# Decoder layer with two attention stages and a routed low-rank feed-forward

A Trainium2 kernel in raw Bass, and a series of changes to it. Each change is traced through the code, then its result is given.

The kernel keeps eight row tiles in `acc` and runs self attention, 32 heads of biased attention over a context, and a routed low-rank feed-forward on them. Sync loads weights through `raw`; ACT writes the high part of each split operand, DVE or Pool the low remainder, and PE multiplies these in three passes into PSUM banks. The first group of two heads is written out in full, groups 1 to 14 run in a `Fori` loop on PE, ACT and DVE, and the last group is again separate. Buffers such as `qt`, `probs_t`, `bias_mask` and the four weight pieces in `w` are reused. Every order between engines comes from counting semaphores raised when instructions complete.

## The inputs

The reference program's inputs, by name, type and shape:

~~~text
x: float32 [8, 128, 512]
ctx_4096: float32 [8, 128, 512]
mask_BxSxS2_bk0: bool [8, 128, 128]
L0_attn_Wqkv: float32 [512, 384]
L0_attn_bqkv: float32 [384]
L0_attn_Wo: float32 [128, 512]
L0_attn_bo: float32 [512]
L0_xattn_position_bias: float32 [32, 128, 128]
L0_xattn_ln_weight: float32 [512]
L0_xattn_w_q: float32 [4096, 512]
L0_xattn_w_k: float32 [4096, 512]
L0_xattn_w_v: float32 [4096, 512]
L0_xattn_w_out: float32 [512, 4096]
L0_ffn_base_W: float32 [512, 512]
L0_ffn_router_W: float32 [8, 512]
L0_ffn_lora_A: float32 [8, 512, 16]
L0_ffn_lora_B: float32 [8, 16, 512]
~~~

## The kernel

This version passes the check below. Parts that the changes do not touch are left out, as marked.

~~~python
from contextlib import ExitStack
import concourse.bass as bass
from concourse import mybir
ALU = mybir.AluOpType
ACT = mybir.ActivationFunctionType
AX = mybir.AxisListType
F32 = mybir.dt.float32
F32R = mybir.dt.float32r
P = 128
B = 8
C = 512
KC = C // P
T = B * P
HEADS = 32
PAIR = 2
GROUPS = HEADS // PAIR
HALF = B // 2
BANK = 512
NE, NR = 8, 16
ROUTED = 256
QKV_COLS, OUT_COLS = slice(0, KC * 3 * P), slice(KC * 3 * P, KC * 3 * P + C)
PIECE = PAIR * C
QKA, WV, WO, QKB = range(4)
EPS = 1e-5
MASKED = -1e30
SCORE_SCALE = float(P) ** -0.5
LORA_SCALE = 32 / 16
def decoder_kernel(nc, x, ctx_t, mask, w_qkv, b_qkv, w_o, b_o, ln_w, pos_bias, weights, w_base, w_routed, w_lora_b, out):
    with ExitStack() as ctx:
        def sb(name, shape, dt=F32):
            return ctx.enter_context(nc.sbuf_tensor(name, shape, dt))
        def sem(name):
            return ctx.enter_context(nc.semaphore(name))
        acc = sb("acc", [P, B, C])
        rows = sb("rows", [P, B, C])
        xt = [sb("xt_hi", [P, KC, T], F32R), sb("xt_lo", [P, KC, T], F32R)]
        ct = [sb("ct_hi", [P, KC, T], F32R), sb("ct_lo", [P, KC, T], F32R)]
        raw = sb("raw", [P, 4, PIECE])
        w = [sb("w_hi", [P, 4, PIECE], F32R), sb("w_lo", [P, 4, PIECE], F32R)]
        raw_a = sb("raw_a", [P, KC * 3 * P + C])
        ot = [sb("ot_hi", [P, PAIR * T], F32R), sb("ot_lo", [P, PAIR * T], F32R)]
        qt = sb("qt", [P, T])
        kt = sb("kt", [P, T])
        v = sb("v", [P, B, PAIR * P])
        probs = sb("probs", [P, B, P])
        probs_t = sb("probs_t", [P, B, P])
        bias = sb("bias", [P, PAIR, P])
        bias_mask = sb("bias_mask", [P, B, P])
        mask_add = sb("mask_add", [P, B, P])
        mask_raw = sb("mask_raw", [P, B, P], mask.dtype)
        has_key = sb("has_key", [P, B])
        b_o_rows = bias_mask[:, 0:C // P, :].rearrange("p b n -> p (b n)")
        b_qkv_cols = sb("b_qkv_cols", [P, 3])
        ln_w_cols = sb("ln_w_cols", [P, KC])
        ident = sb("ident", [P, P])
        earlier = sb("earlier", [P, NE, NE])
        minus_half = sb("minus_half", [P, 2, HALF])
        stats = sb("stats", [P, B, 6])
        mean_var = sb("mean_var", [P, B, 2])
        spread = sb("spread", [P, 2, B])
        rstd = sb("rstd", [P, 2, B])
        rstd_rms = sb("rstd_rms", [P, B])
        neg_mean = sb("neg_mean", [P, B])
        gain = sb("gain", [P, B])
        offset = sb("offset", [P, B])
        shift = sb("shift", [P, B])
        neg_max = sb("neg_max", [P, B])
        sums = sb("sums", [P, B])
        inv = sb("inv", [P, B])
        row_scale = sb("row_scale", [P, B])
        logits = sb("logits", [P, B, NE])
        gates = sb("gates", [P, B, NE])
        beats, ties = (probs_t[:, n:n + 2, :].rearrange("p b (e j) -> p (b e) j", j=NE) for n in (0, 2))
        rank = sb("rank", [P, B, NE])
        top = sb("top", [P, B])
# ... lines 76 to 86 left out
        bank = [ctx.enter_context(nc.psum_tensor(f"bank{i}", [P, BANK], F32)) for i in range(8)]
        QK, SC, TO, VO = bank[0:2], bank[2:4], bank[4:6], bank[6:8]
        ROWS_T = SC + TO
        OWN_OUT = (SC + QK) * 2
        LAST_OUT = (SC + VO + QK) + SC
# ... lines 92 to 95 left out
        small_loaded = sem("small_loaded")
        mask_loaded = sem("mask_loaded")
        bias_loaded = sem("bias_loaded")
        ffn_loaded = sem("ffn_loaded")
# ... lines 100 to 161 left out
        def half(i):
            return slice(HALF * i, HALF * (i + 1))
        def cols(i, n=P):
            return slice(n * i, n * (i + 1))
        def tiles(bank_ap):
            return bank_ap[:, :].rearrange("p (b n) -> p b n", b=HALF)
        block = ctx.enter_context(nc.Block())
        @block.sync
        def _(sp):
# ... lines 171 to 177 left out
            sp.dma_start(ln_w_cols[:, :], ln_w).then_inc(small_loaded, 16)
            sp.dma_start(b_o_rows, b_o.partition_broadcast(P)).then_inc(small_loaded, 16)
            for c in range(KC):
                sp.dma_start(raw[:, c, :], ctx_t[:, c, :]).then_inc(raw_loaded[c], 16)
            sp.dma_start(mask_raw[:, :, :], mask).then_inc(mask_loaded, 16)
            sp.dma_start(bias[:, :, :], pos_bias[0]).then_inc(bias_loaded, 16)
            def load(piece, g):
                sp.dma_start(raw[:, piece, :], weights[g, piece]).then_inc(raw_loaded[piece], 16)
# ... lines 186 to 188 left out
            for piece in (QKA, WV):
                sp.wait_ge(w_lo_ready[piece], 1)
                load(piece, 1)
            def refill(g, last=False):
                sp.wait_ge(w_lo_ready[QKB], g + 1)
                load(QKB, g + 1)
# ... lines 195 to 202 left out
            with sp.Fori(0, GROUPS - 2) as g:
                refill(g)
            refill(GROUPS - 2, last=True)
            n = 0
            for src, width in ((w_base, KC * C), (w_routed, KC * ROUTED), (w_lora_b, C)):
# ... lines 208 to 214 left out
        def _(pool):
            step = [0]
            def chained(ins):
                step[0] += 1
                ins.then_inc(const_step, 1)
                pool.wait_ge(const_step, step[0])
            chained(pool.memset(ident[:, :], 0.0))
            pool.affine_select(out=ident[:, :], in_=ident[:, :], compare_op=ALU.not_equal, fill=1.0, base=0,
                               pattern=[[-1, P]], channel_multiplier=1).then_inc(ident_ready, 1)
            chained(pool.memset(earlier[:, :, :], 1.0))
            pool.affine_select(out=earlier[:, :, :], in_=earlier[:, :, :], compare_op=ALU.is_gt, fill=0.0, base=0,
                               pattern=[[1, NE], [-1, NE]], channel_multiplier=0).then_inc(consts_ready, 1)
            chained(pool.memset(minus_half[:, :, :], -0.5))
            rstd_steps = [0]
            def rstd_chained(ins):
                rstd_steps[0] += 1
                ins.then_inc(rstd_step, 1)
                pool.wait_ge(rstd_step, rstd_steps[0])
            def root(layer, i):
                h, n = half(i), 2 if layer == 1 else 1
                pool.wait_ge(spread_ready, 2 * layer + i + 1)
                ins = pool.tensor_tensor(rstd[:, 0:n, h], spread[:, 0:n, h], minus_half[:, 0:n, :], ALU.pow)
                if layer == 1:
                    rstd_chained(ins)
                    ins = pool.tensor_tensor(rstd_rms[:, h], rstd[:, 0, h], rstd[:, 1, h], ALU.mult)
                if layer:
                    scale = rstd_rms if layer == 1 else rstd[:, 0, :]
                    rstd_chained(ins)
                    ins = pool.tensor_tensor(shift[:, h], neg_mean[:, h], scale[:, h], ALU.mult)
                ins.then_inc(rstd_ready, 1)
            root(0, 0)
            root(0, 1)
            pool.wait_ge(w_o_hi_ready, 1)
            pool.tensor_tensor(ot[1][:, OUT_COLS], raw_a[:, OUT_COLS], ot[0][:, OUT_COLS].bitcast(F32),
                               ALU.subtract).then_inc(w_o_lo_ready, 1)
            for c in range(KC):
                pool.wait_ge(ct_hi_ready, c + 1)
                pool.tensor_tensor(ct[1][:, c, :], raw[:, c, :], ct[0][:, c, :].bitcast(F32),
                                   ALU.subtract).then_inc(ct_lo_ready, 1)
            pool.wait_ge(mask_ready, 1)
            root(1, 0)
            root(1, 1)
            def add_mask(g):
                pool.wait_ge(bias_loaded, 16 * (g + 1))
                for j in range(PAIR):
                    pool.wait_ge(scores_biased, 2 * (PAIR * g + j + 1))
                    pool.tensor_tensor(bias_mask[:, :, :], mask_add[:, :, :],
                                       bias[:, j, :].unsqueeze(1).to_broadcast([P, B, P]),
                                       ALU.add).then_inc(bias_mask_ready, 1)
            with pool.Fori(0, GROUPS) as g:
                add_mask(g)
            pool.wait_ge(ffn_hi_ready, 1)
            pool.tensor_tensor(ffn[1][:, 0:ffn_cols], ffn_raw[:, :], ffn[0][:, 0:ffn_cols].bitcast(F32),
                               ALU.subtract).then_inc(ffn_lo_ready, 1)
            root(2, 0)
            root(2, 1)
        @block.tensor
        def _(pe):
            def three_pass(out_ap, pairs, start=True, stop=True):
                n = len(pairs) * 3
                k = 0
                for lhs, rhs in pairs:
                    for a, b in ((0, 0), (0, 1), (1, 0)):
                        ins = pe.matmul(out_ap, lhs[a], rhs[b], start=start and k == 0, stop=stop and k == n - 1)
                        k += 1
                return ins
            def turn_rows(layer, i):
                if i == 0 and layer:
                    pe.wait_ge(out_added, (0, B, B * (GROUPS + 1))[layer])
                pe.wait_ge(rows_ready, 2 * layer + i + 1)
                for c in range(KC):
                    n = KC * i + c
                    if n >= len(ROWS_T):
                        pe.wait_ge(xt_lo_ready, 2 * KC * layer + n - len(ROWS_T) + 1)
                    for t in range(HALF):
                        ins = pe.transpose(ROWS_T[n % len(ROWS_T)][:, cols(t)],
                                           rows[:, HALF * i + t, cols(c)], ident[:, :])
                    ins.then_inc(rows_t_done, 1)
            def scores(s, i):
                for t in range(HALF):
                    b = HALF * i + t
                    ins = pe.matmul(SC[i][:, cols(t)], qt[:, cols(b)], kt[:, cols(b)], start=True, stop=True)
                ins.then_inc(scores_done, 1)
            def turn_probs(s, halves=(0, 1), banks=TO):
                for i in halves:
                    pe.wait_ge(probs_ready, 2 * s + i + 1)
                    for t in range(HALF):
                        ins = pe.transpose(banks[i][:, cols(t)], probs[:, HALF * i + t, :], ident[:, :])
                    ins.then_inc(probs_turned, 1)
            def weigh_values(s, values, halves=(0, 1)):
                for i in halves:
                    pe.wait_ge((probs_t0_copied, probs_t1_copied)[i], s + 1)
                    for t in range(HALF):
                        b = HALF * i + t
                        ins = pe.matmul(TO[i][:, cols(t)], values(b), probs_t[:, b, :], start=True, stop=True)
                    ins.then_inc(pv_done, 1)
            def project_qk(g, j, steps=range(4), done=0):
                piece = (QKA, QKB)[j]
                pe.wait_ge(w_lo_ready[piece], g + 1)
                for k in steps:
                    part, i = k // 2, k % 2
                    if done >= 2 or j or not isinstance(g, int) or g:
                        pe.wait_ge(qk_copied, 4 * (PAIR * g + j) + done - 1)
                    three_pass(QK[i][:, :],
                               [([s[:, piece, cols(KC * part + c)] for s in w],
                                 [s[:, c, cols(i, BANK)] for s in (xt, ct)[part]])
                                for c in range(KC)]).then_inc(qk_done, 1)
                    done += 1
            def project_v(g, some=range(B), first=False):
                pe.wait_ge(w_lo_ready[WV], g + 1)
                for b in some:
                    if b >= 2:
                        pe.wait_ge(v_copied, B * g + b - 1)
                    elif first:
                        pe.wait_ge(values_copied, b + 1)
                    else:
                        pe.wait_ge(out_added, B * g)
                    three_pass(VO[b % 2][:, 0:PAIR * P],
                               [([s[:, c, cols(b)] for s in ct], [s[:, WV, cols(c, PAIR * P)] for s in w])
                                for c in range(KC)]).then_inc(v_done, 1)
# ... lines 335 to 345 left out
            def head_scores(h):
                pe.wait_ge(qk_copied, 4 * h + 4)
                for i in range(2):
                    pe.wait_ge(scores_biased, 2 * h + i + 1)
                    scores(h + 1, i)
            def turn_head_probs(h):
                pe.wait_ge(ot_lo_ready, 2 * (h + 1))
                turn_probs(h + 1)
            def weigh_head_values(g, j):
                pe.wait_ge(v_copied, B * (g + 1))
                weigh_values(PAIR * g + j + 1, lambda b: v[:, b, cols(j)])
            def group(g, last=False):
                project_qk(g, 0)
                turn_head_probs(PAIR * g - 1)
# ... lines 360 to 373 left out
            def last_out():
                g = GROUPS - 1
                def part(b, j):
                    return three_pass(LAST_OUT[b][:, :],
                                      [([s[:, cols(j * B + b)] for s in ot], [s[:, WO, cols(j, C)] for s in w])],
                                      start=(j == 0), stop=(j == 1))
                pe.wait_ge(qk_copied, 4 * HEADS)
                turn_probs(HEADS, banks=QK)
                pe.wait_ge(w_lo_ready[WO], GROUPS)
                pe.wait_ge(ot_lo_ready, 2 * HEADS)
                pe.wait_ge(scores_biased, 2 * HEADS + 2)
                part(0, 0)
                part(1, 0)
# ... lines 387 to 391 left out
                part(5, 0)
                pe.wait_ge(ot_lo_ready, 2 * HEADS + 2)
                for b in range(B):
                    if b >= 6:
# ... lines 396 to 398 left out
            def follow_rows(out_ap, lhs, layer, i):
                for c in range(KC):
                    pe.wait_ge(xt_lo_ready, 2 * KC * layer + KC * i + c + 1)
                    ins = three_pass(out_ap, [(lhs(c), [s[:, c, cols(i, BANK)] for s in xt])],
                                     start=(c == 0), stop=(c == KC - 1))
                return ins
            def project_qkv(i, parts=(0, 1, 2)):
                for part in parts:
                    n = 3 * i + part
                    if n >= 2:
                        pe.wait_ge(qkv_copied, n - 1)
                    follow_rows(QK[n % 2][:, :], lambda c: [s[:, c, cols(part)] for s in w_qkv_s],
                                0, i).then_inc(qkv_done, 1)
            def turn_values(i):
                pe.wait_ge(qkv_copied, 3 * (i + 1))
                for t in range(HALF):
                    ins = pe.transpose(VO[i][:, cols(t)], vt_a[:, cols(HALF * i + t)], ident[:, :])
                ins.then_inc(values_turned, 1)
            def own_values(i):
                pe.wait_ge(values_copied, i + 1)
                weigh_values(0, lambda b: vt_tiles[:, cols(b)], (i,))
            def own_out(i):
                pe.wait_ge(ot_lo_ready, i + 1)
                pe.wait_ge(w_o_lo_ready, 1)
                for b in range(HALF * i, HALF * (i + 1)):
                    if i:
                        pe.wait_ge(out_added, b - HALF + 1)
                    elif b >= len(SC):
                        pe.wait_ge(qk_copied, b - len(SC) + 1)
                    three_pass(OWN_OUT[b][:, :], [([s[:, cols(b)] for s in ot], w_o_s)]).then_inc(out_done, 1)
            pe.wait_ge(ident_ready, 1)
            turn_rows(0, 0)
            pe.wait_ge(w_qkv_lo_ready, 1)
            project_qkv(0)
            turn_rows(0, 1)
            turn_values(0)
            project_qkv(1, (0,))
            pe.wait_ge(xt_lo_ready, 2 * KC)
            scores(0, 0)
            project_qkv(1, (1, 2))
            pe.wait_ge(qkv_copied, 5)
            scores(0, 1)
            turn_values(1)
            turn_probs(0, (0,))
            pe.wait_ge(ct_lo_ready, KC)
            pe.wait_ge(qkv_copied, 6)
            project_qk(0, 0, (2,), 0)
            own_values(0)
            project_qk(0, 0, (3,), 1)
            turn_probs(0, (1,))
            own_out(0)
            project_v(0, (0,), first=True)
            own_values(1)
            project_v(0, (1,), first=True)
            own_out(1)
            project_v(0, range(2, B))
            turn_rows(1, 0)
            turn_rows(1, 1)
            for i in range(2):
                pe.wait_ge(qk_copied, i + 1)
                follow_rows(QK[i][:, :], lambda c: [s[:, QKA, cols(c)] for s in w], 1, i).then_inc(qk_done, 1)
            project_qk(0, 1, (0,), 0)
            head_scores(0)
            project_qk(0, 1, (1, 2, 3), 1)
            turn_head_probs(0)
            weigh_head_values(0, 0)
            head_scores(1)
            with pe.Fori(1, GROUPS - 1) as g:
                group(g)
            group(GROUPS - 1, last=True)
            last_out()
            base_banks = QK + SC
            def routed(i):
                pe.wait_ge(xt_lo_ready, 2 * KC * 2 + KC * (i + 1))
                for t in range(HALF):
                    b = HALF * i + t
                    three_pass(VO[t // 2][:, cols(t % 2, ROUTED)],
                               [([s[:, c, cols(b)] for s in xt], [s[:, c, :] for s in routed_s])
                                for c in range(KC)]).then_inc(routed_done, 1)
# ... lines 478 to 487 left out
            def turn_mids(i):
                pe.wait_ge(mid_ready, i + 1)
                for t in range(HALF):
                    ins = pe.transpose(TO[i][:, cols(t)], probs[:, HALF * i + t, :], ident[:, :])
                ins.then_inc(mid_turned, 1)
            def lora(i):
                pe.wait_ge(mid_lo_ready, i + 1)
                for t in range(HALF):
                    b = HALF * i + t
                    three_pass(base_banks[t][:, :], [([s[:, cols(b)] for s in ot], lora_b_s)],
                               start=False).then_inc(ffn_done, 1)
            turn_rows(2, 0)
            pe.wait_ge(ffn_lo_ready, 1)
            routed(0)
            base(0, (0, 1))
            turn_rows(2, 1)
            base(0, (2, 3))
            turn_mids(0)
# ... lines 506 to 512 left out
        def _(act):
            def split_rows(layer, i):
                for c in range(KC):
                    n = KC * i + c
                    act.wait_ge(rows_t_done, 2 * KC * layer + n + 1)
                    to, of = xt[0][:, c, cols(i, BANK)], ROWS_T[n % len(ROWS_T)][:, :]
                    scale = ln_w_cols[:, c:c + 1] if layer == 1 else 1.0
                    act.activation(to, of, ACT.Copy, scale=scale).then_inc(xt_hi_ready, 1)
# ... lines 521 to 527 left out
            def normalise_last(i):
                act.wait_ge(rstd_ready, 4 + i + 1)
                for b in range(HALF * i, HALF * (i + 1)):
                    ins = act.activation(rows[:, b, :], acc[:, b, :], ACT.Identity, scale=rstd[:, 0, b:b + 1],
                                         bias=shift[:, b:b + 1])
                ins.then_inc(rows_ready, 1)
            def exponentials(s, i):
                act.wait_ge(max_ready, 2 * s + i + 1)
                for t in range(HALF):
                    b = HALF * i + t
                    ins = act.activation(probs[:, b, :], probs[:, b, :], ACT.Exp, bias=neg_max[:, b:b + 1],
                                         accum_out=sums[:, b:b + 1])
                ins.then_inc(exp_done, 1)
            def copy_probs_t(s, banks=TO):
                act.wait_ge(probs_turned, 2 * s + 1)
                act.copy(probs_t[:, half(0), :], tiles(banks[0])).then_inc(probs_t0_copied, 1)
            def split_out(s, j, halves=(0, 1)):
                for i in halves:
                    act.wait_ge(pv_done, 2 * s + i + 1)
                    act.copy(ot[0][:, cols(2 * j + i, BANK)], TO[i][:, :]).then_inc(ot_hi_ready, 1)
            def split_weights(piece, g):
                act.wait_ge(raw_loaded[piece], 16 * (g + 2))
                act.copy(w[0][:, piece, :], raw[:, piece, :]).then_inc(w_hi_ready[piece], 1)
            def copy_qk(g, j, k, done=None):
                n = 4 * (PAIR * g + j) + (k if done is None else done)
                act.wait_ge(qk_done, n + 1)
                act.copy((qt, kt)[k // 2][:, cols(k % 2, BANK)], QK[k % 2][:, :]).then_inc(qk_copied, 1)
            def copy_v(g, b):
                act.wait_ge(v_done, B * g + b + 1)
                act.copy(v[:, b, :], VO[b % 2][:, 0:PAIR * P]).then_inc(v_copied, 1)
            def group(g, last=False):
                exponentials(PAIR * g, 0)
                copy_qk(g, 0, 0)
                exponentials(PAIR * g, 1)
                copy_qk(g, 0, 1)
                act.wait_ge(qk_done, 8 * g)
                split_weights(QKB, g)
                copy_qk(g, 0, 2)
                copy_qk(g, 0, 3)
                copy_probs_t(PAIR * g)
                split_out(PAIR * g, 1)
                copy_v(g, 0)
                exponentials(PAIR * g + 1, 0)
                copy_v(g, 1)
                copy_v(g, 2)
                exponentials(PAIR * g + 1, 1)
                for b in range(3, B):
                    copy_v(g, b)
                copy_probs_t(PAIR * g + 1)
                if not last:
                    act.wait_ge(qk_done, 8 * g + 4)
                    split_weights(QKA, g + 1)
                    act.wait_ge(v_done, B * (g + 1))
                    split_weights(WV, g + 1)
                if last:
                    for k in range(4):
                        copy_qk(g, 1, k)
                    exponentials(HEADS, 0)
                    exponentials(HEADS, 1)
                    act.wait_ge(ffn_loaded, 48)
                    act.copy(ffn[0][:, 0:ffn_cols], ffn_raw[:, :]).then_inc(ffn_hi_ready, 1)
                act.wait_ge(out_done, B * (g + 1))
                split_weights(WO, g)
                if not last:
                    for k in range(4):
                        copy_qk(g, 1, k)
                split_out(PAIR * g + 1, 0)
            def copy_qkv(i, part):
                act.wait_ge(qkv_done, 3 * i + part + 1)
                act.activation((qt, kt, vt_a)[part][:, cols(i, BANK)], QK[(3 * i + part) % 2][:, :], ACT.Identity,
                               bias=b_qkv_cols[:, part:part + 1]).then_inc(qkv_copied, 1)
            def split_context(c):
                act.wait_ge(raw_loaded[c], 16)
                act.copy(ct[0][:, c, :], raw[:, c, :]).then_inc(ct_hi_ready, 1)
# ... lines 602 to 616 left out
            exponentials(0, 0)
            split_weights(QKA, 0)
            copy_qkv(1, 1)
            split_weights(WV, 0)
            copy_qkv(1, 2)
            copy_probs_t(0)
            exponentials(0, 1)
            copy_qk(0, 0, 2, 0)
            split_out(0, 0, (0,))
            copy_qk(0, 0, 3, 1)
            copy_v(0, 0)
            split_out(0, 0, (1,))
            copy_v(0, 1)
            split_weights(WO, 0)
            copy_v(0, 2)
            normalise(0)
            copy_v(0, 3)
            normalise(1)
            normalise(2)
            copy_v(0, 4)
            normalise(3)
            for b in range(5, B):
                copy_v(0, b)
            split_rows(1, 0)
            split_rows(1, 1)
            split_weights(QKB, 0)
            act.wait_ge(v_done, B)
            split_weights(WV, 1)
            copy_qk(0, 0, 0, 2)
            copy_qk(0, 0, 1, 3)
            act.wait_ge(qk_done, 4)
            split_weights(QKA, 1)
            exponentials(1, 0)
            exponentials(1, 1)
            for k in range(4):
                copy_qk(0, 1, k)
            copy_probs_t(1)
            split_out(1, 0)
            with act.Fori(1, GROUPS - 1) as g:
                group(g)
            group(GROUPS - 1, last=True)
            copy_probs_t(HEADS, QK)
            split_out(HEADS, 1)
            act.wait_ge(ffn_lo_ready, 1)
            normalise_last(0)
            split_rows(2, 0)
            normalise_last(1)
            split_rows(2, 1)
            for i in range(2):
                act.wait_ge(logits_ready, i + 1)
                act.activation(gates[:, half(i), :], logits[:, half(i), :], ACT.Exp).then_inc(gates_exp, 1)
                act.wait_ge(mid_turned, i + 1)
                act.copy(ot[0][:, cols(i, BANK)], TO[i][:, :]).then_inc(mid_hi_ready, 1)
        @block.vector
        def _(dve):
            def add_out(n, b, banks=None):
                dve.wait_ge(out_done, B * n + b + 1)
                dve.tensor_tensor(acc[:, b, :], (banks or VO * HALF)[b][:, :], acc[:, b, :], ALU.add).then_inc(out_added, 1)
            def row_stats(layer, b):
                if layer == 0:
                    dve.wait_ge(x_loaded[b], 16)
                else:
                    dve.wait_ge(out_added, (0, 0, B * GROUPS)[layer] + b + 1)
                dve.bn_stats(stats[:, b, :], acc[:, b, :]).then_inc(stats_step, 1)
            spread_steps = [0]
            def spread_chained(ins):
                spread_steps[0] += 1
                ins.then_inc(spread_step, 1)
                dve.wait_ge(spread_step, spread_steps[0])
            def spreads(layer, i):
                h = half(i)
                var = mean_var[:, h, 1]
                dve.wait_ge(stats_step, B * layer + HALF * (i + 1))
                for b in range(HALF * i, HALF * (i + 1)):
                    ins = dve.bn_aggr(mean_var[:, b, :], stats[:, b, :])
                spread_chained(ins)
                dve.tensor_scalar(neg_mean[:, h], mean_var[:, h, 0], -1.0, None, ALU.mult)
                ins = dve.tensor_scalar(spread[:, 0, h], var, EPS, None, ALU.add)
                if layer == 1:
                    spread_chained(ins)
                    spread_chained(dve.reciprocal(spread[:, 1, h], spread[:, 0, h]))
                    spread_chained(dve.tensor_tensor(spread[:, 1, h], spread[:, 1, h], var, ALU.mult))
                    ins = dve.tensor_scalar(spread[:, 1, h], spread[:, 1, h], EPS, None, ALU.add)
                ins.then_inc(spread_ready, 1)
            def normalise(i):
                dve.wait_ge(rstd_ready, i + 1)
                for b in range(HALF * i, HALF * (i + 1)):
                    ins = dve.tensor_scalar(rows[:, b, :], acc[:, b, :], mean_var[:, b, 0:1], rstd[:, 0, b:b + 1],
                                            ALU.subtract, ALU.mult)
                ins.then_inc(rows_ready, 1)
            def normalise_both():
                dve.wait_ge(rstd_ready, 4)
                for b in range(HALF, B):
                    ins = dve.tensor_scalar(rows[:, b, :], acc[:, b, :], rstd_rms[:, b:b + 1], shift[:, b:b + 1],
                                            ALU.mult, ALU.add)
                ins.then_inc(rows_ready, 1)
            def add_normalised(i):
                h = half(i)
                dve.wait_ge(rstd_ready, 2 + i + 1)
                dve.tensor_scalar(gain[:, h], rstd[:, 0, h], 1.0, None, ALU.add)
                dve.tensor_tensor(offset[:, h], neg_mean[:, h], rstd[:, 0, h], ALU.mult).then_inc(norm_step, 1)
                dve.wait_ge(norm_step, i + 1)
                dve.wait_ge(rows_ready, 2 + i + 1)
                for b in range(HALF * i, HALF * (i + 1)):
                    ins = dve.tensor_scalar(acc[:, b, :], acc[:, b, :], gain[:, b:b + 1], offset[:, b:b + 1],
                                            ALU.mult, ALU.add)
                ins.then_inc(residual_added, 1)
            def split_rows(layer, i):
                for c in range(KC):
                    n = KC * i + c
                    dve.wait_ge(xt_hi_ready, 2 * KC * layer + n + 1)
                    of, hi = ROWS_T[n % len(ROWS_T)][:, :], xt[0][:, c, cols(i, BANK)].bitcast(F32)
                    to = xt[1][:, c, cols(i, BANK)]
                    if layer == 1:
                        ins = dve.scalar_tensor_tensor(out=to, in0=of, scalar=ln_w_cols[:, c:c + 1], in1=hi,
                                                       op0=ALU.mult, op1=ALU.subtract)
                    else:
                        ins = dve.tensor_tensor(to, of, hi, ALU.subtract)
                    ins.then_inc(xt_lo_ready, 1)
            def take_scores(s, i, add=True):
                dve.wait_ge(scores_done, 2 * s + i + 1)
                if add:
                    if i == 0:
                        dve.wait_ge(bias_mask_ready, s)
                    ins = dve.tensor_tensor(probs[:, half(i), :], tiles(SC[i]), bias_mask[:, half(i), :], ALU.add)
                else:
                    ins = dve.tensor_scalar(probs[:, half(i), :], tiles(SC[i]), SCORE_SCALE, None, ALU.mult)
                ins.then_inc(scores_biased, 1)
            def maxima(s, i):
                dve.wait_ge(scores_biased, 2 * s + i + 1)
                dve.tensor_reduce(neg_max[:, half(i)], probs[:, half(i), :], AX.X, ALU.max,
                                  negate=True).then_inc(max_ready, 1)
            def normalise_probs(s, i, masked=True):
                dve.wait_ge(exp_done, 2 * s + i + 1)
                dve.reciprocal(inv[:, half(i)], sums[:, half(i)]).then_inc(inv_ready, 1)
                dve.wait_ge(inv_ready, 2 * s + i + 1)
                scale = inv
                if masked:
                    dve.tensor_tensor(row_scale[:, half(i)], inv[:, half(i)], has_key[:, half(i)],
                                      ALU.mult).then_inc(scale_ready, 1)
                    dve.wait_ge(scale_ready, 2 * s - 2 + i + 1)
                    scale = row_scale
                dve.tensor_tensor(probs[:, half(i), :], probs[:, half(i), :],
                                  scale[:, half(i)].unsqueeze(2).to_broadcast([P, HALF, P]),
                                  ALU.mult).then_inc(probs_ready, 1)
            def copy_probs_t(s, banks=TO):
                dve.wait_ge(probs_turned, 2 * s + 2)
                dve.tensor_copy(probs_t[:, half(1), :], tiles(banks[1])).then_inc(probs_t1_copied, 1)
            def split_out(s, j, halves=(0, 1)):
                for i in halves:
                    dve.wait_ge(ot_hi_ready, 2 * s + i + 1)
                    c = cols(2 * j + i, BANK)
                    dve.tensor_tensor(ot[1][:, c], TO[i][:, :], ot[0][:, c].bitcast(F32),
                                      ALU.subtract).then_inc(ot_lo_ready, 1)
            def split_weights(piece, g):
                dve.wait_ge(w_hi_ready[piece], g + 1)
                dve.tensor_tensor(w[1][:, piece, :], raw[:, piece, :], w[0][:, piece, :].bitcast(F32),
                                  ALU.subtract).then_inc(w_lo_ready[piece], 1)
            def group(g, last=False):
                normalise_probs(PAIR * g, 0)
                normalise_probs(PAIR * g, 1)
                split_weights(QKB, g)
                copy_probs_t(PAIR * g)
                for i in range(2):
                    take_scores(PAIR * g + 1, i)
                for i in range(2):
                    maxima(PAIR * g + 1, i)
                split_out(PAIR * g, 1)
                for i in range(2):
                    normalise_probs(PAIR * g + 1, i)
                copy_probs_t(PAIR * g + 1)
                if last:
                    for i in range(2):
                        take_scores(HEADS, i)
                    for i in range(2):
                        maxima(HEADS, i)
                for b in range(B):
                    if b in (2, 5):
                        if last:
                            normalise_probs(HEADS, b // 4)
                        else:
                            split_weights((QKA, WV)[b // 4], g + 1)
                    add_out(g, b)
                split_weights(WO, g)
                split_out(PAIR * g + 1, 0)
                if not last:
                    for i in range(2):
                        take_scores(PAIR * g + 2, i)
                    for i in range(2):
                        maxima(PAIR * g + 2, i)
            for b in range(HALF):
                row_stats(0, b)
            spreads(0, 0)
            normalise(0)
            dve.wait_ge(w_qkv_hi_ready, 1)
            dve.tensor_tensor(ot[1][:, QKV_COLS], raw_a[:, QKV_COLS], ot[0][:, QKV_COLS].bitcast(F32),
                              ALU.subtract).then_inc(w_qkv_lo_ready, 1)
            split_rows(0, 0)
            for b in range(HALF, B):
                row_stats(0, b)
            spreads(0, 1)
            normalise(1)
            split_rows(0, 1)
            def copy_values(i):
                dve.wait_ge(values_turned, i + 1)
                dve.tensor_copy(vt_tiles[:, cols(i, BANK)], VO[i][:, :]).then_inc(values_copied, 1)
            def add_b_o(i):
                if i == 0:
                    dve.wait_ge(small_loaded, 48)
                for b in range(HALF * i, HALF * (i + 1)):
                    dve.tensor_tensor(acc[:, b, :], acc[:, b, :], b_o_rows, ALU.add).then_inc(bo_added, 1)
            take_scores(0, 0, add=False)
            maxima(0, 0)
            copy_values(0)
            add_b_o(0)
            normalise_probs(0, 0, masked=False)
            add_b_o(1)
            split_weights(QKA, 0)
            take_scores(0, 1, add=False)
            maxima(0, 1)
            copy_values(1)
            split_weights(WV, 0)
            normalise_probs(0, 1, masked=False)
            split_out(0, 0, (0,))
            dve.wait_ge(mask_loaded, 16)
            dve.tensor_scalar(mask_add[:, :, :], mask_raw[:, :, :], -1.0, -MASKED, ALU.add,
                              ALU.mult).then_inc(mask_ready, 1)
            copy_probs_t(0)
            dve.wait_ge(bo_added, B)
            for b in range(HALF):
                add_out(0, b, OWN_OUT)
            split_out(0, 0, (1,))
            for b in range(HALF):
                row_stats(1, b)
            spreads(1, 0)
            for b in range(HALF, B):
                add_out(0, b, OWN_OUT)
            for b in range(HALF, B):
                row_stats(1, b)
            spreads(1, 1)
            add_normalised(0)
            normalise_both()
            add_normalised(1)
            split_rows(1, 0)
            split_rows(1, 1)
            split_weights(QKB, 0)
            dve.tensor_reduce(has_key[:, :], mask_raw[:, :, :], AX.X, ALU.max).then_inc(mask_step, 1)
            for i in range(2):
                take_scores(1, i)
            for i in range(2):
                maxima(1, i)
            split_weights(WV, 1)
            dve.wait_ge(mask_step, 1)
            for i in range(2):
                normalise_probs(1, i)
            split_weights(QKA, 1)
            copy_probs_t(1)
            split_out(1, 0)
            for i in range(2):
                take_scores(2, i)
            for i in range(2):
                maxima(2, i)
            split_weights(WO, 0)
            dve.wait_ge(residual_added, 2)
            with dve.Fori(1, GROUPS - 1) as g:
                group(g)
            group(GROUPS - 1, last=True)
            copy_probs_t(HEADS, QK)
            split_out(HEADS, 1)
            for b in range(HALF):
                add_out(GROUPS, b, LAST_OUT)
            for b in range(HALF):
                row_stats(2, b)
            spreads(2, 0)
            for b in range(HALF, B):
# ... lines 892 to 898 left out
            def chained(ins):
                steps[0] += 1
                ins.then_inc(route_step, 1)
                dve.wait_ge(route_step, steps[0])
            def route(i):
# ... lines 904 to 920 left out
                chained(dve.tensor_tensor(ties4, others, own, ALU.is_equal))
                chained(dve.tensor_tensor(ties4, ties4, before, ALU.mult))
                chained(dve.tensor_tensor(beats[:, :, :], beats[:, :, :], ties[:, :, :], ALU.add))
                chained(dve.tensor_reduce(rank[:, h, :].rearrange("p t e -> p (t e)"), beats[:, :, :], AX.X, ALU.add))
                chained(dve.scalar_tensor_tensor(out=logits[:, h, :], in0=rank[:, h, :], scalar=1.5,
                                                 in1=gates[:, h, :], op0=ALU.is_lt, op1=ALU.mult))
                chained(dve.tensor_reduce(top_sum[:, h], logits[:, h, :], AX.X, ALU.add))
                chained(dve.reciprocal(top[:, h], top_sum[:, h]))
# ... lines 929 to 937 left out
            def split_mid(i):
                dve.wait_ge(mid_hi_ready, i + 1)
                dve.tensor_tensor(ot[1][:, cols(i, BANK)], TO[i][:, :], ot[0][:, cols(i, BANK)].bitcast(F32),
                                  ALU.subtract).then_inc(mid_lo_ready, 1)
            def results(i):
                for t in range(HALF):
                    b = HALF * i + t
                    dve.wait_ge(ffn_done, b + 1)
                    dve.tensor_tensor(acc[:, b, :], (QK + SC)[t][:, :], acc[:, b, :], ALU.add).then_inc(result_ready, 1)
            dve.wait_ge(consts_ready, 1)
            route(0)
# ... lines 949 to 953 left out
def kernel(x, ctx_4096, mask_BxSxS2_bk0, L0_attn_Wqkv, L0_attn_bqkv, L0_attn_Wo, L0_attn_bo,
# ... lines 955 to 959 left out
    def chunked(a):
        a = np.asarray(a)
        return a.reshape(KC, P, a.shape[1]).transpose(1, 0, 2).reshape(P, KC * a.shape[1])
# ... lines 963 to 990 left out
    for name, a in arrays.items():
        a = np.ascontiguousarray(a)
        sent[f"in_{name}"] = a
        args.append(nc.dram_tensor(f"in_{name}", a.shape, mybir.dt.from_np(a.dtype), kind="ExternalInput").ap())
    args.append(nc.dram_tensor("out_rows", (P, B, C), F32, kind="ExternalOutput").ap())
# ... lines 996 to 999 left out
~~~

## The check

Each version is built for the chip and then run in the instruction-level simulator with its race detector on. The run must end, and the outputs must be finite and agree with the reference within bounds. A version can fail by a data race (a PSUM bank conflict among them), a semaphore race, a deadlock, NaN or inf, wrong values, a read of memory that it has not written, or a refusal by the build. The simulator fills memory that was never written with NaN and refuses most reads of bytes that still belong to an earlier tile.

## Change 1, to the kernel above

~~~diff
--- before.py
+++ after.py
@@ -251,9 +251,9 @@
                 pool.wait_ge(ct_hi_ready, c + 1)
                 pool.tensor_tensor(ct[1][:, c, :], raw[:, c, :], ct[0][:, c, :].bitcast(F32),
                                    ALU.subtract).then_inc(ct_lo_ready, 1)
-            pool.wait_ge(mask_ready, 1)
             root(1, 0)
             root(1, 1)
+            pool.wait_ge(mask_ready, 1)
             def add_mask(g):
                 pool.wait_ge(bias_loaded, 16 * (g + 1))
                 for j in range(PAIR):
@@ -452,9 +452,8 @@
             project_v(0, (1,), first=True)
             own_out(1)
             project_v(0, range(2, B))
-            turn_rows(1, 0)
-            turn_rows(1, 1)
             for i in range(2):
+                turn_rows(1, i)
                 pe.wait_ge(qk_copied, i + 1)
                 follow_rows(QK[i][:, :], lambda c: [s[:, QKA, cols(c)] for s in w], 1, i).then_inc(qk_done, 1)
             project_qk(0, 1, (0,), 0)
@@ -573,10 +572,11 @@
                 exponentials(PAIR * g + 1, 1)
                 for b in range(3, B):
                     copy_v(g, b)
+                    if b == 5 and not last:
+                        act.wait_ge(qk_done, 8 * g + 4)
+                        split_weights(QKA, g + 1)
                 copy_probs_t(PAIR * g + 1)
                 if not last:
-                    act.wait_ge(qk_done, 8 * g + 4)
-                    split_weights(QKA, g + 1)
                     act.wait_ge(v_done, B * (g + 1))
                     split_weights(WV, g + 1)
                 if last:
@@ -784,6 +784,8 @@
                 split_out(PAIR * g, 1)
                 for i in range(2):
                     normalise_probs(PAIR * g + 1, i)
+                if not last:
+                    split_weights(QKA, g + 1)
                 copy_probs_t(PAIR * g + 1)
                 if last:
                     for i in range(2):
@@ -791,12 +793,11 @@
                     for i in range(2):
                         maxima(HEADS, i)
                 for b in range(B):
-                    if b in (2, 5):
-                        if last:
-                            normalise_probs(HEADS, b // 4)
-                        else:
-                            split_weights((QKA, WV)[b // 4], g + 1)
+                    if last and b in (2, 5):
+                        normalise_probs(HEADS, b // 4)
                     add_out(g, b)
+                if not last:
+                    split_weights(WV, g + 1)
                 split_weights(WO, g)
                 split_out(PAIR * g + 1, 0)
                 if not last:
@@ -830,7 +831,6 @@
             copy_values(0)
             add_b_o(0)
             normalise_probs(0, 0, masked=False)
-            add_b_o(1)
             split_weights(QKA, 0)
             take_scores(0, 1, add=False)
             maxima(0, 1)
@@ -838,17 +838,16 @@
             split_weights(WV, 0)
             normalise_probs(0, 1, masked=False)
             split_out(0, 0, (0,))
-            dve.wait_ge(mask_loaded, 16)
-            dve.tensor_scalar(mask_add[:, :, :], mask_raw[:, :, :], -1.0, -MASKED, ALU.add,
-                              ALU.mult).then_inc(mask_ready, 1)
             copy_probs_t(0)
-            dve.wait_ge(bo_added, B)
+            dve.wait_ge(bo_added, HALF)
             for b in range(HALF):
                 add_out(0, b, OWN_OUT)
+            add_b_o(1)
             split_out(0, 0, (1,))
             for b in range(HALF):
                 row_stats(1, b)
             spreads(1, 0)
+            dve.wait_ge(bo_added, B)
             for b in range(HALF, B):
                 add_out(0, b, OWN_OUT)
             for b in range(HALF, B):
@@ -856,9 +855,11 @@
             spreads(1, 1)
             add_normalised(0)
             normalise_both()
-            add_normalised(1)
             split_rows(1, 0)
             split_rows(1, 1)
+            dve.wait_ge(mask_loaded, 16)
+            dve.tensor_scalar(mask_add[:, :, :], mask_raw[:, :, :], -1.0, -MASKED, ALU.add,
+                              ALU.mult).then_inc(mask_ready, 1)
             split_weights(QKB, 0)
             dve.tensor_reduce(has_key[:, :], mask_raw[:, :, :], AX.X, ALU.max).then_inc(mask_step, 1)
             for i in range(2):
@@ -870,6 +871,7 @@
             for i in range(2):
                 normalise_probs(1, i)
             split_weights(QKA, 1)
+            add_normalised(1)
             copy_probs_t(1)
             split_out(1, 0)
             for i in range(2):
~~~

The change reorders first-layer work (turn_rows, add_b_o(1), the mask_add write, add_normalised(1)) and, in group, moves split_weights(QKA, g + 1) earlier and DVE's WV split later. Two things are to be checked: whether add_b_o(1) finishes reading b_o_rows before add_mask overwrites bias_mask, and whether the QKA split overwrites w only after project_qk(g, 0) has read it, without a circular wait.

`add_b_o(1)` issues four adds that read `b_o_rows`, a view of `bias_mask[:, 0:4, :]`; each raises `bo_added`. DVE then meets `dve.wait_ge(bo_added, B)`, which 4 + 4 increments satisfy only once all eight adds have completed. The `mask_add` write that raises `mask_ready` is issued behind that wait, and Pool waits for `mask_ready` before `add_mask`, so the reads come first. Ahead of that write, `add_normalised(0)` and `normalise_both()` need `rstd_ready` 3 and 4; Pool's two roots post these before Pool waits for `mask_ready`.

`project_qk(g, 0)` brings `qk_done` to 8g + 4. ACT waits for that count before it writes `w[0]`, and DVE writes `w[1]` behind `w_hi_ready[QKA]`. `copy_qk(g, 0, 3)`, earlier on ACT, needs the same count, so this wait adds no dependence.

DVE's split needs ACT past `copy_v(g, 5)`. `project_v` waits for `w_lo_ready[WV]` g + 1 and `out_added` 8g, both posted before this group, and for ACT's own `v_copied`. ACT's `exponentials(PAIR * g + 1, 1)` needs maxima that DVE issues above the split. No circle closes.

Verdict: it passes the check.

Result: the version passed the check.

## Change 2, on top of change 1

~~~diff
--- before.py
+++ after.py
@@ -646,9 +646,11 @@
             copy_qk(0, 0, 1, 3)
             act.wait_ge(qk_done, 4)
             split_weights(QKA, 1)
+            act.wait_ge(scores_done, 4)
+            copy_qk(0, 1, 0)
             exponentials(1, 0)
             exponentials(1, 1)
-            for k in range(4):
+            for k in range(1, 4):
                 copy_qk(0, 1, k)
             copy_probs_t(1)
             split_out(1, 0)
@@ -847,7 +849,6 @@
             for b in range(HALF):
                 row_stats(1, b)
             spreads(1, 0)
-            dve.wait_ge(bo_added, B)
             for b in range(HALF, B):
                 add_out(0, b, OWN_OUT)
             for b in range(HALF, B):
~~~

The change removes the DVE wait for bo_added to reach B, and moves copy_qk(0, 1, 0) before exponentials(1, 0) behind a wait on scores_done. Two things are to be checked: whether the remaining waits order the acc writes of add_b_o(1) before add_out reads rows HALF to B, and whether scores_done at 4 covers every matmul reading the qt half that copy_qk overwrites.

Between `add_b_o(1)` and the `add_out` of row 4, DVE issues `split_out(0, 0, (1,))`, four `bn_stats` and `spreads(1, 0)`. The first wait in `spreads` is `stats_step` at 8 + 4 = 12, which needs `bn_stats` instructions queued behind all four bias adds. The Trainium skill's page "VectorE: DVE Perf Modes" says that a semaphore or one intervening DVE op removes a stale same-engine read; here both stand in between. `out_done` 5 also depends on `own_out(1)`, which waits for `ot_lo_ready` 2 from that `split_out`. Rows 4 to 7 of `acc` hold the bias when they are read. The `mask_add` write that lets Pool's `add_mask` overwrite `b_o_rows` stands behind the same `stats_step` wait.

`copy_qk(0, 1, 0)` writes `qt[:, 0:512]`. `scores(0, 0)` and `scores(0, 1)` bring `scores_done` to 2. `head_scores(0)` runs `scores(1, 0)`, which reads those columns and posts 3, then `scores(1, 1)`, which posts 4. Matmuls complete in program order, so 4 covers every reader. PE needs `qk_copied` 4, `w_lo_ready[QKB]` 1 and `scores_biased` 2 for this; ACT's share of that stands above its wait. The copy's own `qk_done` 5 is posted before `head_scores(0)`.

Verdict: it passes the check.

Result: the version passed the check.

## Change 3, to the kernel above

~~~diff
--- before.py
+++ after.py
@@ -49,7 +49,7 @@
         mask_add = sb("mask_add", [P, B, P])
         mask_raw = sb("mask_raw", [P, B, P], mask.dtype)
         has_key = sb("has_key", [P, B])
-        b_o_rows = bias_mask[:, 0:C // P, :].rearrange("p b n -> p (b n)")
+        b_o_rows = probs_t[:, 0:C // P, :].rearrange("p b n -> p (b n)")
         b_qkv_cols = sb("b_qkv_cols", [P, 3])
         ln_w_cols = sb("ln_w_cols", [P, KC])
         ident = sb("ident", [P, P])
~~~

The change makes b_o_rows a view of the first half of probs_t instead of the first half of bias_mask. Two things are to be checked: whether both add_b_o calls finish reading b_o_rows before copy_probs_t(0) on ACT writes that half of probs_t, and whether every other writer of those bytes, beats and ties included, is ordered after the b_o load and its last reader.

`b_o_rows` is here `probs_t[:, 0:4, :]`, and ACT's `copy_probs_t(0)` writes `probs_t[:, half(0), :]`, the same bytes. That copy waits for `probs_turned` 1, posted by PE's `turn_probs(0, (0,))`, which waits for `probs_ready` 1, posted by DVE's `normalise_probs(0, 0, masked=False)`. DVE issues `add_b_o(0)` above that call, so the chain covers its four reads. It issues `add_b_o(1)` below the call, so the chain ends before the four adds for rows 4 to 7.

Those adds raise `bo_added`, but `dve.wait_ge(bo_added, B)` holds DVE, not ACT. Between `exponentials(0, 0)` and the copy, ACT's waits are for `raw_loaded` and `qkv_done`.

The other writers are ordered. `add_b_o(0)` waits for `small_loaded` 48 ahead of `normalise_probs`, so the load lands before ACT's write. DVE's `copy_probs_t` writes `half(1)`, other bytes. `beats` and `ties` lie in tiles 0 to 3 but are written on DVE in `route`, after all heads.

The ACT write to `probs_t` is therefore unordered against DVE's reads in `add_b_o(1)`, up to the one for row 7: a data race.

Verdict: it fails with a data race.

Result: the version failed with a data race.

~~~text
RaceCondition: Single-core race (core 0)
WRITE(probs_t) without proper synchronization with prior op READ(probs_t) which is DVE instruction #50, but this WRITE is only synchronized with DVE instructions through #46.
Prior Instruction I-2345 : DVE TensorTensor out=[dt.float32@acc_set+3584:[[4096, 128], [1, 512]]] in=[dt.float32@acc_set+3584:[[4096, 128], [1, 512]], dt.float32@probs_t_set:[[1024, 128], [1, 512]]] op=AluOpType.add  update:S[bo_added]++1
Current Instruction I-1904 : ACT TensorCopy wait:S[probs_turned]>=1 out=[dt.float32@probs_t_set:[[1024, 128], [1, 512]]] in=[dt.float32@bank4_set:[[512, 128], [1, 512]]]  update:S[probs_t0_copied]++1
~~~

## Change 4, to the kernel above

~~~diff
--- before.py
+++ after.py
@@ -646,9 +646,11 @@
             copy_qk(0, 0, 1, 3)
             act.wait_ge(qk_done, 4)
             split_weights(QKA, 1)
+            act.wait_ge(scores_done, 4)
+            copy_qk(0, 1, 0)
             exponentials(1, 0)
             exponentials(1, 1)
-            for k in range(4):
+            for k in range(1, 4):
                 copy_qk(0, 1, k)
             copy_probs_t(1)
             split_out(1, 0)
~~~

The change moves copy_qk(0, 1, 0) on ACT ahead of exponentials(1, 0) and exponentials(1, 1), and puts a wait for scores_done to reach 4 before it. Two things are to be checked: whether scores_done at 4 means that all head_scores(0) matmuls have read qt, and whether the tensor engine can reach that count without anything ACT does after the new wait.

`scores_done` rises once per call of `scores`. `scores(0, 0)` and `scores(0, 1)` bring it to 2; `head_scores(0)` calls `scores(1, 0)`, which reads `qt` columns 0 to 511, and `scores(1, 1)`, which reads 512 to 1023, bringing it to 4. Each increment sits on the last of four matmuls, and the Trainium skill's page "TensorE: Matmul & The Clock Gate" says that matmuls end in program order. At 4 all eight have read `qt`, so `copy_qk(0, 1, 0)` may write columns 0 to 511.

Ahead of those calls PE runs `follow_rows` behind `qk_copied` 1 and 2, then `project_qk(0, 1, (0,), 0)` behind `qk_copied` 3 and `w_lo_ready[QKB]` 1. `head_scores(0)` needs `qk_copied` 4 and `scores_biased` 1 and 2. ACT issues four `copy_qk` calls, both `split_rows(1, i)` and `split_weights(QKB, 0)` above the new wait. DVE issues its own `split_weights(QKB, 0)` and `take_scores(0, 1, add=False)` before it first waits for `exp_done` 3, which `exponentials(1, 0)` posts.

The copy's own `qk_done` 5 comes from that `project_qk`, ahead of `head_scores(0)`. PE reaches 4 while ACT stands at the wait.

Verdict: it passes the check.

Result: the version passed the check.
